# A change to a kernel

A Trainium2 kernel in raw Bass. Each change is traced through the code before it is run; then its result is given, and at the end why.

## The inputs

From the reference program:

~~~python
kernel_name = 'mk_prb_d1_jaxref_r8_c63ea5'
~~~

The reference program's inputs, by name, type and shape:

~~~text
L0_attn_x: float32 [4, 1024, 128]
L0_attn_W_attn: float32 [128, 384]
L0_attn_b_attn: float32 [384]
L0_attn_W_proj: float32 [128, 128]
L0_attn_b_proj: float32 [128]
L0_attn_score_gain: float32 []
L0_ffn_gate_w: float32 [128, 8]
L0_ffn_gate_b: float32 [8]
L0_ffn_w1: float32 [8, 128, 256]
L0_ffn_b1: float32 [8, 256]
L0_ffn_w2: float32 [8, 128, 256]
L0_ffn_b2: float32 [8, 256]
L0_ffn_wg: float32 [8, 256, 256]
L0_ffn_bg: float32 [8, 256]
L0_ffn_w3: float32 [8, 256, 128]
L0_ffn_b3: float32 [8, 128]
~~~

## The kernel

This version passes the check below. Parts that the changes do not touch are left out, as marked.

~~~python
from contextlib import ExitStack
import concourse.bass as bass
from concourse import mybir
F32 = mybir.dt.float32
BF16 = mybir.dt.bfloat16
I32 = mybir.dt.int32
ALU = mybir.AluOpType
ACT = mybir.ActivationFunctionType
AX = mybir.AxisListType.X
P = 128
LN_EPS = 1e-5
SMALL = 1e-6
HUGE = 1e30
TINY = 1e-37
HALF = 512
TERMS = ((0, 3, 0), (3, 5, 1), (5, 6, 2))
NK = 6
VW = 10
SUM_R, SUM_U = 8, 9
def wait(engine, semaphore, value):
    if isinstance(value, int) and value <= 0:
        return
    engine.wait_ge(semaphore, value)
def layer_kernel(nc, x, w_attn, b_attn, w_proj, b_proj, score_gain, gate_w, gate_b,
                 w1, b1, w2, b2, wg, bg, w3, b3, out):
    B, T, C = x.shape
    E, _, F = w1.shape
    H = 16
    D = C // H
    N = B * T
    NT = N // P
    TB = T // P
    assert C == P and D == 8 and F == 2 * P
    TOPK = 2
    NX = -(-(N * TOPK + E * (P - 1)) // P)
    NX += -NX % 4
    XW = C + 2
    NQ = B * H // 4
    CH = T // HALF
    STEPS = [(c, j) for c in range(CH) for j in range(TB) if P * j < HALF * (c + 1)]
    NS = len(STEPS)
    NH = 2 * NS
    LOW = [max(0, P * j - HALF * c) for c, j in STEPS]
    DIAG = [P * j >= HALF * c for c, j in STEPS]
    ND = 2 * sum(DIAG)
    masks_to = lambda y: y // NH * ND + sum(DIAG[z // 2] for z in range(y % NH + 1))
    PIECES, MCOLS = [], TB - 1
# ... lines 48 to 63 left out
    NP = len(PIECES)
    ENDS = [max(k for k in range(NS) if STEPS[k][0] == c) for c in range(CH)]
    LAST = [2 * max(k for k in range(NS) if STEPS[k][0] == c) + 1 for c in range(CH)]
    PLAN = ["V", "VA", "V", "VA", "V", "VA", "VA", "VA", "", "V", "", "", "V", "", "", "",
            "V", "VA", "V", "VA", "V", "VA", "VA", "VA"]
    PIECE_OF = [(h, e) for h in range(NH) for e in PLAN[h]]
    assert len(PIECE_OF) == NP
    R_POOL = {1, 3, 5, 7, 8, 10, 12, 14, 17, 19, 21, 23}
    RLAG, AVLAG = 2, 5
    NU, NW = 8, 8
    NSLOT, NPB = 5, 2
    QUAD_SLOTS = -(-4 * NS // NSLOT) * NSLOT
    slot_of = lambda n: n % (4 * NS) % NSLOT
    def slot_free(n):
        q, k = divmod(n, 4 * NS)
        v = q * QUAD_SLOTS + k - NSLOT
        return v // QUAD_SLOTS * 4 * NS + min(v % QUAD_SLOTS + 1, 4 * NS)
    def pieces_done(m, engine):
        q, k = divmod(m, NP)
        return q * sum(e == engine for _, e in PIECE_OF) + sum(e == engine for _, e in PIECE_OF[:k + 1])
    NE = B - 1
    MID = NQ // 2 - 1
    def by_pool(i, y):
        if isinstance(i, int) and (i == 0 and y < POOL_FROM or i > 0 and y < 0):
            return False
        return y % NH in R_POOL
    POOL_FROM = 2 * NH - 16
    DRAIN = ((0, 1), (2, 3), (4, 5))
    ROUTE_M, ROUTE_PLACES, ROUTE_STEPS = 13, 30, 33
    ctx = ExitStack()
    with ctx:
        def sb(name, shape, dt=F32):
            return ctx.enter_context(nc.sbuf_tensor(name, shape, dt))
        def sem(name):
            return ctx.enter_context(nc.semaphore(name))
        def dram(name, shape, dt=F32):
            return nc.dram_tensor(name, shape, dt, kind="Internal").ap()
        qk_d = dram("qk_stacked", [2, B * P, NK, T], BF16)
# ... lines 102 to 106 left out
        ys_d = dram("weighted_y", [N * TOPK + 4 * P, C])
        ident = sb("ident", [P, P])
        tri = sb("earlier", [P, P])
        ones = sb("ones", [P, P])
        causal = sb("causal", [P, P])
        usel = sb("usel", [P, VW])
        iota8 = sb("iota8", [P, E])
        iota_t = sb("iota_t", [P, NT])
        iota_x = sb("iota_x", [P, NX + 4])
        wa = sb("wa", [P, 3 * C])
        wgate = sb("wgate", [P, E])
        wp = sb("wp", [P, C])
        bq = sb("bq", [P, 1])
        bq_s = sb("bq_s", [P, 1])
        bv = sb("bv", [P, C])
        sel = sb("sel", [P, TB, C])
        bgate = sb("bgate", [P, E])
        bp = sb("bp", [P, C])
        gain = sb("gain", [P, 1])
        gsign = sb("gsign", [P, 4])
# ... lines 127 to 131 left out
        logit = sb("logit", [P, NT, E])
# ... lines 133 to 138 left out
        w12, wgs, w3s, b12, bgs, b3s = [weights.enter_context(nc.sbuf_tensor(name, shape, F32)) for name, shape in (
# ... lines 140 to 143 left out
        x_t = weights.enter_context(nc.sbuf_tensor("x_t", [P, NT, C], F32))
        qkf = x_t[:, :, :].rearrange("p n c -> p (n c)").rearrange("p (a s t) -> p a s t", a=2, s=2)
        early = weights.enter_context(ExitStack())
        xnb = [early.enter_context(nc.sbuf_tensor(f"xnb{i}", [P, TB, C], F32)) for i in range(2)]
        xnT = [early.enter_context(nc.sbuf_tensor(f"xnT{i}", [P, T], F32)) for i in range(2)]
        vb = [early.enter_context(nc.sbuf_tensor(f"vb{i}", [P, 4, TB, 4, VW], F32)) for i in range(2)]
        xnT_all = early.enter_context(nc.sbuf_tensor("xnT_all", [P, B, T], F32))
        early.close()
        parts = [weights.enter_context(nc.sbuf_tensor(f"parts{b}", [P, 2, 3, T], BF16)) for b in (0, 2)]
        weights.enter_context(nc.sbuf_tensor("rest_of_vb", [P, 2 * (TB * C + T + 4 * TB * 4 * VW) - 6 * T], F32))
        parts.append(weights.enter_context(nc.sbuf_tensor("parts3", [P, 2, 3, T], BF16)))
# ... lines 155 to 160 left out
        bank = [ctx.enter_context(nc.psum_tensor(f"bank{i}", [P, 2, HALF], F32)) for i in range(4)]
        c_pool, c_vec = sem("constants_pool"), sem("constants_vec")
        w_in, w_ffn = sem("small_weights_in"), sem("ffn_weights_in")
        x_in, w_late = [sem("x_in0"), sem("x_in1")], sem("late_weights_in")
        xn_ready = [sem("xn_ready_vec"), sem("xn_ready_pool")]
        s_gain = sem("gain_sign")
        ln_v, ln_s = sem("ln_vector"), sem("ln_sqrt")
        xnb_ready, tr_done, xnT_ready = sem("xnb_ready"), sem("xn_transposed"), sem("xnT_ready")
        xnT_kept = sem("xnT_kept")
        q_mm, k_mm, v_mm, g_mm = sem("q_mm"), sem("k_mm"), sem("v_mm"), sem("gate_mm")
        qk_f = sem("qk_float_ready")
        v_ev, lg_ev, k_mean, m_mm = sem("v_evacuated"), sem("logits_evacuated"), sem("k_mean"), sem("k_mean_mm")
        part_a, part_b = sem("part_rounded"), sem("second_part_rounded_vec")
        part_v, part_p = [[sem(f"{n}_{e}") for e in ("pool", "vec")] for n in ("part_rest", "last_part_rounded")]
        part_out = [sem(f"parts_stored{b}") for b in range(B)]
        v_out = [sem("v_stored0"), sem("v_stored1")]
        route, r_mm, r_exp = sem("route"), sem("route_mm"), sem("route_exp")
        z_out, row_end, xs_out = sem("xs_emptied"), sem("row_ends"), sem("xs_scattered")
        qk_in = [sem("quad_in0"), sem("quad_in1")]
# ... lines 180 to 195 left out
        B_POOL = 2
# ... lines 197 to 200 left out
        def tmp(name, shape, dt=F32):
            return phase.enter_context(nc.sbuf_tensor(name, shape, dt))
# ... lines 203 to 215 left out
        phase.enter_context(nc.sbuf_tensor("before_rest", [P, NU * 2 * HALF], F32))
# ... lines 217 to 220 left out
        U = [tmp(f"U{i}", [P, 2, HALF]) for i in range(NU)]
        W = [tmp(f"W{i}", [P, 2, HALF]) for i in range(NW)]
# ... lines 223 to 226 left out
        QS = [tmp(f"QS{i}", [P, 2, T], BF16) for i in range(2)]
        KS = [tmp(f"KS{i}", [P, 4, T], BF16) for i in range(2)]
        VS = [tmp(f"VS{i}", [P, TB, 4, VW]) for i in range(2)]
# ... lines 230 to 239 left out
        sg = [tmp(f"sg{i}", [P, F]) for i in range(2)]
        sT = [tmp(f"sT{i}", [P, 2, P]) for i in range(2)]
        mrow, sums, fw = tmp("mrow", [P, NE, H, TB]), tmp("sums", [P, 2, NE, P]), tmp("fw", [P, 3, NE * P])
        phase.close()
        x_v = x.rearrange("b (t p) c -> p (b t) c", p=P)
        out_v = out.rearrange("b (t p) c -> p (b t) c", p=P)
        flat = [bk[:, :, :].rearrange("p a n -> p (a n)") for bk in bank]
        row = lambda v: v.rearrange("(a n) -> a n", a=1)
        s_q = s_d.rearrange("k (q g) t -> q k g t", g=4)
        v_bias = bv[:, :].unsqueeze(1).to_broadcast([P, TB, C])
        qk_q = qk_d.rearrange("s (q hh r d) k t -> s q r (d k) hh t", hh=2, r=2, d=D)
        def rows_of(ap, n):
            return ap.to_broadcast([P, n])
        score = lambda n: bank[slot_of(n) // 2][:, slot_of(n) % 2, :]
        piece = lambda m: bank[2 + m % NPB][:, 1, :]
        def piece_sums(engine, bs, to, quads):
            for e in "VA":
                engine.wait_ge(p_used[e], pieces_done(NP * quads - 1, e))
            by_n = msum[:, :, :, :].rearrange("p (b q) g n -> p n b (q g)", b=B)
            for n in range(TB):
                if n == TB - 1:
                    engine.memset(to[:, :, :, n], 0.0).then_inc(m_row, 1)
                elif TB - 1 + n < MCOLS:
                    engine.tensor_tensor(to[:, :, :, n], by_n[:, n, bs, :], by_n[:, TB - 1 + n, bs, :], ALU.add).then_inc(m_row, 1)
                else:
                    engine.tensor_copy(to[:, :, :, n], by_n[:, n, bs, :]).then_inc(m_row, 1)
        rounds = [x for b in range(B + 1) for x in ((b, 0), (b - 1, 1)) if 0 <= x[0] < B and x[0] < B - 2 * x[1]]
        rounded = lambda b, n, s: 2 * rounds.index((b, n)) + 2 - s
        def take_off(engine, b, s, n):
            e, par = divmod(b, 2)
            if n == 0:
                engine.wait_ge(part_a, rounded(b, 0, s))
                if e:
                    engine.wait_ge(part_p[0], 2 * par + 2 - s)
                engine.tensor_tensor(rest[par][:, s, :], qkf[:, par, s, :], parts[b][:, s, 0, :], ALU.subtract).then_inc(part_v[e], 1)
            else:
                engine.wait_ge(part_b if e else part_a, 2 * par + 2 - s if e else rounded(b, 1, s))
                engine.wait_ge(part_v[e], 2 * par + 2 - s)
                engine.tensor_tensor(parts[b][:, s, 2, :], rest[par][:, s, :], parts[b][:, s, 1, :],
                                     ALU.subtract).then_inc(part_p[e], 1)
        def experts(engine, t):
            at = 4 * (t - 1) if not isinstance(t, int) or t else 0
            return nc.values_load_multi_w_load_instructions(
                te[0:1, at:at + 8] if isinstance(at, int) else te[0:1, bass.ds(at, 8)], engines=[engine],
                min_val=0, max_val=E - 1, skip_runtime_bounds_check_because="te is a minimum with E - 1")[1]
        block = ctx.enter_context(nc.Block())
        @block.sync
        def _(sp):
# ... lines 288 to 292 left out
            for k in range(4):
                sp.dma_start(empty_rows[:, :, k, :], xt4[:, k:k + 1, :].to_broadcast([P, NX // 4, XW])).then_inc(z_out, 16)
            with sp.Fori(0, B // 2) as i:
                for par in range(2):
                    sp.wait_ge(v_ev, i * 2 + par + 3)
                    for hq in range(4):
                        sp.dma_start(v_d[i * 8 + par * 4 + hq].rearrange("p t n -> p (t n)"),
                                     vb[par][:, hq].rearrange("p t g n -> p (t g n)")).then_inc(v_out[par], 16)
            def load_quad(q, par):
                for r in range(2):
                    rows = slice(64 * r, 64 * r + NK * D)
                    sp.dma_start(QS[par][rows, :, :], qk_q[0, q, r]).then_inc(qk_in[par], 16)
                    sp.dma_start(KS[par][rows, r::2, :], qk_q[1, q, r]).then_inc(qk_in[par], 16)
                sp.dma_start(VS[par][:, :, :, :].rearrange("p t g n -> p t (g n)"), v_d[q]).then_inc(qk_in[par], 16)
            def store_quad(q, i, par):
                sp.wait_ge(acc_ev, (q + 1) * CH)
                for k, at in enumerate((SUM_R, SUM_U)):
                    sp.dma_start(s_q[q, k], yq[par][at::32, :, :].rearrange("g c n -> g (c n)")).then_inc(s_out[par], 16)
                for g in range(4):
                    sp.dma_start(y_d[q * 4 + g], yq[par][32 * g:32 * g + D, :, :].rearrange("p c n -> p (c n)"),
                                 ).then_inc(y_out[par], 16)
            for b in range(B):
                of_b = parts[b]
                for n in range(3):
                    for s in (1, 0):
                        if n < 2:
                            wait(sp, *((part_a, rounded(b, n, s)) if n == 0 or b < B // 2 else (part_b, 2 * (b % 2) + 2 - s)))
                        else:
                            sp.wait_ge(part_p[b // 2], 2 * (b % 2) + 2 - s)
# ... lines 322 to 332 left out
            def next_quad(i, par):
                store_quad(i * 2 + par, i, par)
                sp.wait_ge(u_used, i * (2 * NH) + (par + 1) * NH)
                load_quad(i * 2 + (par + 2), par)
# ... lines 337 to 345 left out
            for to, v, n in ((b12[:, :, 0:F], b1, F), (b12[:, :, F:2 * F], b2, F), (bgs[:, :, :], bg, F), (b3s[:, :, :], b3, C)):
                sp.dma_start(to, v.rearrange("(a e) n -> a e n", a=1).to_broadcast([P, E, n])).then_inc(w_ffn, 16)
            with sp.Fori(1, MID - 1) as i:
                for par in range(2):
# ... lines 350 to 354 left out
            def ffn_sp(i, k):
                wait(sp, f["tx"], i - 3)
                sp.dma_start(xt[k][:, :], xs_t[i]).then_inc(fx[k], 16)
            for i in range(8):
                ffn_sp(i, i % 4)
            def load_y(b):
                sp.dma_start(yT[b][:, :], y_d[b * H:(b + 1) * H].rearrange("h d t -> (h d) t")).then_inc(y_in[b], 16)
            def ffn_tiles_sp(lo, hi):
                with sp.Fori(lo, hi) as t:
                    for k in range(4):
                        ffn_sp(t * 4 + k, k)
# ... lines 366 to 413 left out
            def store(lo, hi):
                sp.dma_start(out_v[:, lo:hi, :], xr[:, lo:hi, :]).then_inc(res_out, 16)
# ... lines 416 to 425 left out
        def _(pool):
            pool.memset(ident[:, :], 0.0).then_inc(c_pool, 1)
            pool.memset(tri[:, :], 0.0).then_inc(c_pool, 1)
            pool.memset(ones[:, :], 1.0).then_inc(c_pool, 1)
            pool.memset(sel[:, :, :], 0.0).then_inc(c_pool, 1)
            pool.memset(xt4[:, :, :], 0.0).then_inc(c_pool, 1)
# ... lines 432 to 451 left out
            with pool.Fori(0, B // 2) as i:
                at = bass.ds(i * 2 * TB + TB, TB)
                of_row = lambda k: lnw[:, k, at].unsqueeze(2).to_broadcast([P, TB, C])
                pool.tensor_tensor(xn[:, at, :], x_t[:, at, :], of_row(4), ALU.subtract).then_inc(xn_ready[1], 1)
                pool.wait_ge(xn_ready[1], i * 2 + 1)
                pool.tensor_tensor(xn[:, at, :], xn[:, at, :], of_row(3), ALU.mult).then_inc(xn_ready[1], 1)
            for par in range(2):
                pool.memset(QS[par][:, :, :], 0.0).then_inc(c_pool, 1)
# ... lines 460 to 464 left out
            pool.wait_ge(z_out, 16 * 4)
            pool.wait_ge(route, ROUTE_STEPS)
            for k in range(TOPK):
                wait(pool, xs_out, 16 * k * NT)
# ... lines 469 to 499 left out
            def x_and_bias(b):
                pool.wait_ge(x_again, 16)
                pool.wait_ge(w_late, 48)
                some = xr[:, b * TB:(b + 1) * TB, :]
                pool.tensor_tensor(some, some, bp[:, :].unsqueeze(1).to_broadcast([P, TB, C]), ALU.add).then_inc(res_x, 1)
            def times_scale(b):
                pool.wait_ge(y_in[b], 16)
                pool.wait_ge(sc_in[b], 16)
                pool.tensor_tensor(yT[b][:, :], yT[b][:, :], scale[b][:, :], ALU.mult).then_inc(yn_ready, 1)
# ... lines 509 to 523 left out
            pool.wait_ge(res_y, NE)
            for b in range(B_POOL):
                tiles = slice(b * TB, (b + 1) * TB)
                pool.wait_ge(gathered[b], 16 * TOPK)
                for k in range(TOPK):
                    wait(pool, res_p, b * TOPK + k)
                    pool.tensor_tensor(xr[:, tiles, :], xr[:, tiles, :], gat[:, k, tiles, :], ALU.add).then_inc(res_p, 1)
        @block.scalar
        def _(act):
            act.dma_start(wa[:, :], w_attn).then_inc(w_in, 16)
            act.dma_start(gain[:, :], rows_of(score_gain, 1)).then_inc(w_in, 16)
            act.dma_start(bq[:, :], b_attn[0:C].rearrange("(p a) -> p a", a=1)).then_inc(w_in, 16)
            act.dma_start(bv[:, :], rows_of(row(b_attn[2 * C:3 * C]), C)).then_inc(w_in, 16)
            act.dma_start(wgate[:, :], gate_w).then_inc(w_in, 16)
            act.dma_start(bgate[:, :], rows_of(row(gate_b), E)).then_inc(w_late, 16)
            act.dma_start(wp[:, :], w_proj).then_inc(w_late, 16)
            act.dma_start(bp[:, :], rows_of(row(b_proj), C)).then_inc(w_late, 16)
            act.wait_ge(ln_v, 3 * B + 1)
            act.activation(lnw[:, 1, :], lnw[:, 0, :], ACT.Sqrt).then_inc(ln_s, 1)
            act.wait_ge(w_in, 16 * 5)
            act.activation(gsign[:, 0:1], gain[:, :], ACT.Sign).then_inc(s_gain, 1)
            act.activation(gsign[:, 1:2], gain[:, :], ACT.Abs).then_inc(s_gain, 1)
            act.wait_ge(s_gain, 1)
            act.activation(bq_s[:, :], bq[:, :], ACT.Copy, scale=gsign[:, 0:1]).then_inc(s_gain, 1)
            act.wait_ge(s_gain, 3)
            with act.Fori(0, B // 2) as i:
                for par in range(2):
                    act.wait_ge(xn_ready[par], i * (1 + par) + (1 + par))
                    act.copy(xnb[par][:, :, :], xn[:, bass.ds(i * 2 * TB + par * TB, TB), :]).then_inc(xnb_ready, 1)
                for par in range(2):
                    act.wait_ge(tr_done, i * 2 + par + 1)
                    act.activation(xnT[par][:, :], flat[par], ACT.Identity,
                                   accum_out=ksum[:, bass.ds(i * 2 + par, 1)]).then_inc(xnT_ready, 1)
                for par in range(2):
                    act.wait_ge(g_mm, i * 2 + par + 1)
                    act.copy(logit[:, bass.ds(i * 2 * TB + par * TB, TB), :].rearrange("p t e -> p (t e)"),
                             bank[par][:, 0, 0:TB * E]).then_inc(lg_ev, 1)
                for par in range(2):
                    act.wait_ge(xnT_ready, i * 2 + par + 1)
                    act.copy(xnT_all[:, bass.ds(i * 2 + par, 1), :].rearrange("p a t -> p (a t)"),
                             xnT[par][:, :]).then_inc(xnT_kept, 1)
            for b, n in rounds:
                par = b % 2
                if (b, n) == (B - 1, 0):
                    act.wait_ge(route, ROUTE_PLACES)
                    act.activation(rs[:, 5, :], rs[:, 4, :], ACT.Exp).then_inc(r_exp, 1)
                if n == 0:
                    act.wait_ge(m_mm, b + 1)
                    act.activation(k_off[:, par:par + 1], bank[2][:, 0, 0:1], ACT.Copy, scale=-1.0 / T).then_inc(k_mean, 1)
                    act.wait_ge(k_mm, b + 1)
                    act.wait_ge(k_mean, b + 1)
                    act.activation(qkf[:, par, 1, :], flat[0], ACT.Identity, bias=k_off[:, par:par + 1]).then_inc(qk_f, 1)
                    act.wait_ge(q_mm, b + 1)
                    act.activation(qkf[:, par, 0, :], flat[1], ACT.Identity,
                                   scale=gsign[:, 0:1], bias=bq_s[:, 0:1]).then_inc(qk_f, 1)
                    for stored in v_out:
                        act.wait_ge(stored, 64 * min(b, B // 2) + 1)
                for s in (1, 0):
                    if n == 0:
                        act.wait_ge(qk_f, 2 * b + 4 - s)
                    else:
                        act.wait_ge(part_v[b // 2], 2 * par + 2 - s)
                    act.copy(parts[b][:, s, n, :], rest[par][:, s, :] if n else qkf[:, par, s, :]).then_inc(part_a, 1)
            act.wait_ge(route, ROUTE_STEPS)
            def attention_act(i, first, drain, xs=range(2 * NH)):
                for x in xs:
# ... lines 590 to 616 left out
                    if z % NH in LAST and not ((z < 0 and first) or (z >= 0 and drain)):
# ... lines 618 to 621 left out
                        if not (isinstance(q, int) and q < 2):
                            act.wait_ge(y_out[z // NH % 2], 64 * (i + z // NH // 2) + z // NH % 2)
                            act.wait_ge(s_out[z // NH % 2], 32 * (i + z // NH // 2) + z // NH % 2)
                        act.copy(yq[z // NH % 2][:, STEPS[z % NH // 2][0], :], bank[3][:, 0, :]).then_inc(acc_ev, 1)
            def msum_at(q, g, col):
                return msum[:, q, g, col:col + 1] if isinstance(q, int) else msum[:, bass.ds(q, 1), g, col]
# ... lines 628 to 630 left out
            def ffn_act(i, par, lo, hi):
                o = 1 - par
                if lo >= 0 and hi > 0:
                    act.wait_ge(f["tx"], i + 1)
                    wait(act, f["mx"], i - 1)
                    act.copy(xT[par][:, :], bank[0][:, 0, 0:P]).then_inc(f["cx"], 1)
                if lo >= 2 and hi > -2:
                    act.wait_ge(f["tz"], i - 1)
                    wait(act, f["mg"], i - 3)
                    act.copy(zT[par][:, :, :].rearrange("p a n -> p (a n)"), bank[1][:, 0, 0:F]).then_inc(f["cz"], 1)
                if lo >= 3 and hi > -3:
                    act.wait_ge(f["bg"], i - 2)
                    wait(act, f["ts"], i - 4)
                    act.activation(sg[o][:, :], gb[o][:, :], ACT.Silu).then_inc(f["sl"], 1)
                if lo >= 4 and hi > -4:
                    act.wait_ge(f["ts"], i - 3)
                    wait(act, f["my"], i - 5)
                    act.copy(sT[par][:, :, :].rearrange("p a n -> p (a n)"), bank[2][:, 0, 0:F]).then_inc(f["cs"], 1)
            for i in range(8):
                if i < len(DRAIN):
# ... lines 651 to 658 left out
            attention_act(MID, True, False)
            attention_act(MID + 1, False, True)
        @block.tensor
        def _(pe):
            pe.wait_ge(c_pool, 13)
            pe.wait_ge(w_in, 16 * 5)
            with pe.Fori(0, B // 2) as i:
                for par in range(2):
                    pe.wait_ge(xnb_ready, i * 2 + par + 1)
                    for t in range(TB):
                        last = pe.transpose(flat[par][:, t * P:(t + 1) * P], xnb[par][:, t, :], ident[:, :])
                    last.then_inc(tr_done, 1)
                for par in range(2):
                    pe.wait_ge(xnT_ready, i * 2 + par + 1)
                    for t in range(TB):
                        last = pe.matmul(bank[par][:, 0, t * E:(t + 1) * E], xnT[par][:, t * P:(t + 1) * P], wgate[:, :],
                                         start=True, stop=True)
                    last.then_inc(g_mm, 1)
                for par in range(2):
                    pe.wait_ge(v_ev, i * 2 + par + 1)
                    for t in range(TB):
                        last = pe.matmul(flat[2 + par][:, t * P:(t + 1) * P], xnT[par][:, t * P:(t + 1) * P],
                                         wa[:, 2 * C:3 * C], start=True, stop=True)
                    last.then_inc(v_mm, 1)
            def k_and_q(b):
                pe.wait_ge(xnT_kept, b + 1)
                for s, done in ((1, k_mm), (0, q_mm)):
                    pe.wait_ge(qk_f, b * 2 + 2 - s)
                    if s == 1:
                        pe.matmul(bank[2][:, 0, 0:1], wa[:, C:2 * C], ksum[:, bass.ds(b, 1)],
                                  start=True, stop=True).then_inc(m_mm, 1)
                    for c in range(CH):
                        last = pe.matmul(bank[1 - s][:, c, :], wa[:, s * C:(s + 1) * C],
                                         xnT_all[:, bass.ds(b, 1), c * HALF:(c + 1) * HALF].rearrange("p a t -> p (a t)"),
                                         start=True, stop=True)
                    last.then_inc(done, 1)
            pe.wait_ge(v_ev, B + 2)
            pe.wait_ge(lg_ev, B)
            k_and_q(0)
            k_and_q(1)
            pe.wait_ge(route, ROUTE_M)
            m_all = rt[4][:, :, :].rearrange("p t e -> p (t e)")
            pe.matmul(bank[3][:, 0, 0:NT * E], tri[:, :], m_all, start=True, stop=True).then_inc(r_mm, 1)
            pe.matmul(bank[3][:, 1, 0:NT * E], ones[:, :], m_all, start=True, stop=True).then_inc(r_mm, 1)
            with pe.Fori(2, B) as b:
                k_and_q(b)
            def attention_pe(i, first, drain, xs=range(2 * NH)):
                for x in xs:
                    par, h = divmod(x, NH)
                    if not drain:
                        c, j = STEPS[h // 2]
                        lo, p = LOW[h // 2], h % 2
                        if h == 0:
                            pe.wait_ge(qk_in[par], (i + 1) * (16 * 5))
                        for r in range(2):
                            wait(pe, w_done, i * (4 * NH) + slot_free(2 * x + r))
                            pe.matmul(score(2 * x + r)[:, 0:HALF - lo], KS[par][:, 2 * p + r, P * j:P * (j + 1)],
                                      QS[par][:, p, HALF * c + lo:HALF * (c + 1)], start=True, stop=True).then_inc(s_ready, 1)
                    for m, (at_h, e) in enumerate(PIECE_OF):
                        if not drain and at_h == h:
                            before = PIECE_OF[m - NPB][1]
                            wait(pe, p_used[before], i * pieces_done(2 * NP - 1, before)
                                 + pieces_done(par * NP + m - NPB, before))
                            at = 0
                            for g, n, k, w, _ in PIECES[m]:
                                last = pe.matmul(piece(m)[:, at:at + w], QS[par][:, g // 2, P * n:P * (n + 1)],
                                                 KS[par][:, g, k:k + w], start=True, stop=True)
                                at += w
                            last.then_inc(p_ready, 1)
                    y, z = x - AVLAG, x - AVLAG - 1
                    has_r = not ((y < 0 and first) or (y >= 0 and drain))
                    has_u = not ((z < 0 and first) or (z >= 0 and drain))
                    if has_r:
                        pe.wait_ge(r_ready[y % NW], i * (2 * NH // NW) + (y // NW + 1))
                    if has_u and z % NH not in LAST:
                        average(z, U[z % NU], True).then_inc(u_used, 1)
                    if has_r:
                        if STEPS[y % NH // 2][1] == 0 and y % 2 == 0:
                            wait(pe, acc_ev, i * (2 * CH) + (y // NH * CH + STEPS[y % NH // 2][0]))
                        average(y, W[y % NW], False).then_inc(r_used, 1)
                        if y % NH in LAST:
                            average(y, U[y % NU], True).then_inc(u_used, 1)
            def average(y, src, of_u):
                c, j = STEPS[y % NH // 2]
                lo = LOW[y % NH // 2]
                for r in range(2):
                    g = y % 2 * 2 + r
                    last = pe.matmul(bank[3][32 * g:32 * g + VW, 0, lo:HALF],
                                     usel[:, :] if of_u else VS[y // NH % 2][:, j, g, :], src[:, r, 0:HALF - lo],
                                     start=(j == 0 and not of_u), stop=(y % NH // 2 in ENDS and of_u),
                                     skip_group_check=True)
                return last
            pe.wait_ge(route, ROUTE_STEPS)
            pe.wait_ge(qk_f, 2 * B + 2)
            attention_pe(0, True, False)
# ... lines 754 to 806 left out
            def ffn_tiles_pe(lo, hi):
                with pe.Fori(lo, hi) as t:
                    es = experts(mybir.EngineType.PE, t)
                    for k in range(4):
                        ffn_pe(t * 4 + k, t, k, 9, 1, lambda back: es[k - back + 5])
# ... lines 812 to 849 left out
        def _(vec):
            vec.memset(usel[:, :], 0.0).then_inc(c_vec, 1)
            vec.memset(msum[:, :, :, :], 0.0).then_inc(c_vec, 1)
            for par in range(2):
                vec.memset(vb[par][:, :, :, :, :], 0.0).then_inc(c_vec, 1)
            vec.wait_ge(c_vec, 4)
            vec.memset(usel[:, SUM_U:SUM_U + 1], 1.0).then_inc(c_vec, 1)
            for par in range(2):
                vec.memset(vb[par][:, :, :, :, SUM_R], 1.0).then_inc(v_out[par], 1)
                vec.memset(gate_v[:, :], 0.0).then_inc(v_ev, 1)
                vec.wait_ge(v_ev, par + 1)
                vec.memset(rest[par][:, 0, 0:1], 0.0).then_inc(qk_f, 1)
            for n, stored in enumerate((y_out, s_out)):
                vec.memset(k_off[:, n:n + 1], 0.0).then_inc(stored[1], 1)
            with vec.Fori(0, B // 2) as i:
                for par in range(2):
# ... lines 866 to 875 left out
                    vec.wait_ge(ln_v, i * 6 + 3 * par + 2)
                    vec.tensor_copy(mv[:, bass.ds(first, TB), :], mvb[:, :, :]).then_inc(ln_v, 1)
            vec.wait_ge(ln_v, 3 * B)
            vec.tensor_scalar(lnw[:, 0, :], mv[:, :, 1], LN_EPS, None, ALU.add).then_inc(ln_v, 1)
            vec.wait_ge(ln_s, 1)
            vec.reciprocal(lnw[:, 2, :], lnw[:, 1, :]).then_inc(ln_v, 1)
            vec.wait_ge(ln_v, 3 * B + 2)
            vec.tensor_tensor(lnw[:, 3, :], lnw[:, 0, :], lnw[:, 2, :], ALU.mult).then_inc(ln_v, 1)
            vec.wait_ge(ln_v, 3 * B + 3)
            vec.tensor_tensor(lnw[:, 4, :], lnw[:, 3, :], lnw[:, 1, :], ALU.add).then_inc(ln_v, 1)
            vec.wait_ge(ln_v, 3 * B + 4)
            vec.reciprocal(lnw[:, 2, :], lnw[:, 4, :]).then_inc(ln_v, 1)
# ... lines 888 to 890 left out
            vec.tensor_copy(lnw[:, 4, :], mv[:, :, 0]).then_inc(ln_v, 1)
            vec.wait_ge(ln_v, 3 * B + 7)
            with vec.Fori(0, B // 2) as i:
                for t in range(TB):
                    at = bass.ds(i * 2 * TB + t, 1)
                    last = vec.tensor_scalar(xn[:, at, :].rearrange("p a c -> p (a c)"),
                                             x_t[:, at, :].rearrange("p a c -> p (a c)"),
                                             lnw[:, 4, at], lnw[:, 3, at], ALU.subtract, ALU.mult)
                last.then_inc(xn_ready[0], 1)
            vec.wait_ge(w_in, 16 * 5)
            with vec.Fori(0, B // 2) as i:
                for par in range(2):
                    vec.wait_ge(v_mm, i * 2 + par + 1)
                    vec.wait_ge(v_out[par], i * 64 + 1)
                    for hq in range(4):
                        heads = lambda ap: ap[:, :, hq * 4 * D:(hq + 1) * 4 * D].rearrange("p t (g d) -> p t g d", d=D)
                        last = vec.tensor_tensor(vb[par][:, hq, :, :, 0:D], heads(flat[2 + par].rearrange("p (t c) -> p t c", c=C)),
                                                 heads(v_bias), ALU.add)
                    last.then_inc(v_ev, 1)
            steps = [0]
            def chain(*instructions):
                steps[0] += 1
                instructions[-1].then_inc(route, 1)
                vec.wait_ge(route, steps[0])
            by_e = lambda v: v.unsqueeze(2).to_broadcast([P, NT, E])
            e_of = iota8[:, :].unsqueeze(1).to_broadcast([P, NT, E])
            vec.wait_ge(c_pool, 13)
            vec.wait_ge(lg_ev, B)
            vec.wait_ge(w_late, 48)
            chain(vec.tensor_tensor(logit[:, :, :], logit[:, :, :], bgate[:, :].unsqueeze(1).to_broadcast([P, NT, E]), ALU.add))
            chain(vec.tensor_reduce(rs[:, 0, :], logit[:, :, :], AX, ALU.max))
            chain(vec.tensor_tensor(rt[0][:, :, :], logit[:, :, :], by_e(rs[:, 0, :]), ALU.is_equal))
            chain(vec.tensor_tensor(rt[1][:, :, :], rt[0][:, :, :], e_of, ALU.mult))
            chain(vec.tensor_reduce(rs[:, 1, :], rt[1][:, :, :], AX, ALU.min))
            chain(vec.tensor_tensor(rt[2][:, :, :], e_of, by_e(rs[:, 1, :]), ALU.is_equal))
            chain(vec.scalar_tensor_tensor(rt[0][:, :, :], rt[2][:, :, :], -HUGE, logit[:, :, :], ALU.mult, ALU.add))
            chain(vec.tensor_reduce(rs[:, 2, :], rt[0][:, :, :], AX, ALU.max))
            chain(vec.tensor_tensor(rt[1][:, :, :], rt[0][:, :, :], by_e(rs[:, 2, :]), ALU.is_equal))
            chain(vec.tensor_tensor(rt[3][:, :, :], rt[1][:, :, :], e_of, ALU.mult))
            chain(vec.tensor_reduce(rs[:, 3, :], rt[3][:, :, :], AX, ALU.min))
            chain(vec.tensor_tensor(rt[5][:, :, :], e_of, by_e(rs[:, 3, :]), ALU.is_equal),
                  vec.tensor_tensor(rs[:, 4, :], rs[:, 2, :], rs[:, 0, :], ALU.subtract))
            chain(vec.tensor_tensor(rt[4][:, :, :], rt[2][:, :, :], rt[5][:, :, :], ALU.add))
            assert steps[0] == ROUTE_M, steps
            vec.wait_ge(r_mm, 2)
            total = bank[3][:, 1, 0:NT * E].rearrange("p (t e) -> p t e", e=E)
            chain(vec.tensor_copy(rt[0][:, :, :], total))
            a, b_ = rt[0], rt[1]
            k = 1
            while k < NT:
                chain(vec.tensor_copy(b_[:, 0:k, :], a[:, 0:k, :]),
                      vec.tensor_tensor(b_[:, k:, :], a[:, k:, :], a[:, 0:NT - k, :], ALU.add))
                a, b_, k = b_, a, 2 * k
            upto, free = a, b_
            rank = bank[3][:, 0, 0:NT * E].rearrange("p (t e) -> p t e", e=E)
            chain(vec.tensor_tensor(rc[:, :, :], upto[:, NT - 1, :].unsqueeze(2).to_broadcast([P, E, NT]),
                                    iota_t[:, :].unsqueeze(1).to_broadcast([P, E, NT]), ALU.is_gt),
                  vec.tensor_tensor(rt[3][:, :, :], rank, upto[:, :, :], ALU.add))
            chain(vec.tensor_reduce(rce[:, 0, :], rc[:, :, :], AX, ALU.add),
                  vec.tensor_tensor(free[:, :, :], rt[3][:, :, :], total, ALU.subtract))
            a, k = 0, 1
            for b_ in (1, 2, 3):
                chain(vec.tensor_copy(rce[:, b_, 0:k], rce[:, a, 0:k]),
                      vec.tensor_tensor(rce[:, b_, k:], rce[:, a, k:], rce[:, a, 0:E - k], ALU.add))
# ... lines 955 to 968 left out
            def parts_of(b):
                for s in (1, 0):
                    take_off(vec, b, s, 0)
                for s in (1, 0):
                    vec.wait_ge(part_v[1], 2 * (b % 2) + 2 - s)
                    vec.tensor_copy(parts[b][:, s, 1, :], rest[b % 2][:, s, :]).then_inc(part_b, 1)
                for s in (1, 0):
                    take_off(vec, b, s, 1)
# ... lines 977 to 984 left out
            def attention_vec(i, masks=0):
                def mask(x):
                    if 0 <= x < masks and DIAG[x % NH // 2]:
                        vec.wait_ge(w_done, i * (4 * NH) + 2 * (x + 1))
                        vec.tensor_tensor(W[x % NW][:, :, 0:P], W[x % NW][:, :, 0:P],
                                          causal[:, :].unsqueeze(1).to_broadcast([P, 2, P]), ALU.mult).then_inc(w_mask, 1)
                for x in range(2 * NH):
                    par, h = divmod(x, NH)
# ... lines 993 to 1021 left out
            def ffn_vec(i, t, k, lo, hi, expert):
                par, o = k % 2, 1 - k % 2
                at_6 = bass.ds(i - 6, 1) if not isinstance(i, int) else slice(i - 6, i - 5)
                if lo >= 1 and hi > -1:
                    e = expert(1)
                    vec.wait_ge(f["mx"], i)
                    vec.tensor_tensor(xb[o][:, :], bank[0][:, 1, :], b12[:, bass.ds(e, 1), :].rearrange("p a n -> p (a n)"),
                                      ALU.add).then_inc(f["bx"], 1)
                    vec.wait_ge(f["bx"], i)
                    wait(vec, f["tz"], i - 2)
                    vec.tensor_tensor(zb[o][:, :], xb[o][:, 0:F], xb[o][:, F:2 * F], ALU.mult).then_inc(f["z"], 1)
                if lo >= 3 and hi > -3:
# ... lines 1034 to 1036 left out
                    vec.tensor_tensor(gb[o][:, :], bank[1][:, 1, 0:F], bgs[:, bass.ds(e, 1), :].rearrange("p a n -> p (a n)"),
                                      ALU.add).then_inc(f["bg"], 1)
                if lo >= 6:
                    vec.wait_ge(f["by"], i - 5)
# ... lines 1041 to 1043 left out
                if lo >= 5 and hi > -5:
# ... lines 1045 to 1047 left out
                    vec.tensor_tensor(yb[k - 1][:, :], bank[2][:, 1, 0:C], b3s[:, bass.ds(e, 1), :].rearrange("p a n -> p (a n)"),
                                      ALU.add).then_inc(f["by"], 1)
            es = experts(mybir.EngineType.DVE, 0)
            for i in range(8):
                ffn_vec(i, i // 4, i % 4, i, 1, lambda back: es[i - back + 1])
            def ffn_tiles_vec(lo, hi):
                with vec.Fori(lo, hi) as t:
                    es = experts(mybir.EngineType.DVE, t)
                    for k in range(4):
                        ffn_vec(t * 4 + k, t, k, 9, 1, lambda back: es[k - back + 5])
            def scales(at, ms, sums, fw):
                vec.tensor_tensor(fw[:, 1, :], sums[:, 1, :], ms, ALU.add).then_inc(fin_v, 1)
                vec.wait_ge(fin_v, at + 1)
                vec.tensor_scalar(fw[:, 2, :], fw[:, 1, :], 2.0 / T, SMALL, ALU.mult, ALU.add).then_inc(fin_v, 1)
                vec.wait_ge(fin_v, at + 2)
                vec.scalar_tensor_tensor(fw[:, 1, :], fw[:, 2, :], gsign[:, 3:4], fw[:, 2, :], ALU.mult, ALU.mult).then_inc(fin_v, 1)
                vec.wait_ge(fin_v, at + 3)
                vec.tensor_tensor(fw[:, 2, :], fw[:, 1, :], fw[:, 1, :], ALU.mult).then_inc(fin_v, 1)
                vec.wait_ge(fin_v, at + 4)
                vec.scalar_tensor_tensor(fw[:, 1, :], fw[:, 2, :], SMALL, sums[:, 0, :], ALU.mult, ALU.add).then_inc(fin_v, 1)
                vec.wait_ge(fin_v, at + 5)
                vec.tensor_scalar(fw[:, 2, :], fw[:, 1, :], TINY, None, ALU.max).then_inc(fin_v, 1)
                vec.wait_ge(fin_v, at + 6)
                vec.reciprocal(fw[:, 0, :], fw[:, 2, :]).then_inc(fin_v, 1)
            es = experts(mybir.EngineType.DVE, 2)
# ... lines 1073 to 1082 left out
            for b in range(NE):
# ... lines 1084 to 1088 left out
                some = xr[:, b * TB:(b + 1) * TB, :]
                vec.tensor_tensor(some, flat[3].rearrange("p (t c) -> p t c", c=C), some, ALU.add).then_inc(res_y, 1)
            es = experts(mybir.EngineType.DVE, NX // 4)
            for i in range(NX, NX + 6):
# ... lines 1093 to 1095 left out
            for k in range(TOPK):
                for b in range(B_POOL, B):
# ... lines 1098 to 1100 left out
                    tiles = slice(b * TB, (b + 1) * TB)
                    vec.tensor_tensor(xr[:, tiles, :], xr[:, tiles, :], gat[:, k, tiles, :], ALU.add).then_inc(res_v, 1)
            vec.wait_ge(sums_in, 16 * (2 + 2 + 4))
            vec.wait_ge(ms_t, 2)
# ... lines 1105 to 1107 left out
            for c in range(CH):
                vec.wait_ge(rb_mm, c + 1)
                half = slice(c * HALF, (c + 1) * HALF)
                vec.tensor_tensor(yT_l[:, half], yT_l[:, half], flat[1][:, half], ALU.mult).then_inc(yn_ready, 1)
            for c in range(CH):
                vec.wait_ge(proj, NE + c + 1)
                some = xr[:, NE * TB + c * TB // CH:NE * TB + (c + 1) * TB // CH, :]
                vec.tensor_tensor(some, bank[2][:, c, :].rearrange("p (t c) -> p t c", c=C), some, ALU.add).then_inc(res_y, 1)
_INS = ["L0_attn_x", "L0_attn_W_attn", "L0_attn_b_attn", "L0_attn_W_proj", "L0_attn_b_proj", "L0_attn_score_gain",
        "L0_ffn_gate_w", "L0_ffn_gate_b", "L0_ffn_w1", "L0_ffn_b1", "L0_ffn_w2", "L0_ffn_b2", "L0_ffn_wg",
        "L0_ffn_bg", "L0_ffn_w3", "L0_ffn_b3"]
def kernel(**inputs):
# ... lines 1120 to 1124 left out
    for name in _INS:
# ... lines 1126 to 1129 left out
        args.append(nc.dram_tensor("in_" + name, a.shape, mybir.dt.from_np(a.dtype), kind="ExternalInput").ap())
    shape = np.asarray(inputs["L0_attn_x"]).shape
    args.append(nc.dram_tensor("out", shape, F32, kind="ExternalOutput").ap())
# ... lines 1133 to 1136 left out
~~~

## The check

Each version is built for the chip and then run in the instruction-level simulator with its race detector on. The run must end, and the outputs must be finite and agree with the reference within bounds. A version can fail by a data race, a semaphore race, a deadlock, NaN or inf, wrong values, a read of memory that it has not written, or a refusal by the build. The simulator fills memory that was never written with NaN and refuses most reads of bytes that still belong to an earlier tile.

## Change 1, to the kernel above

~~~diff
--- before.py
+++ after.py
@@ -113,8 +113,7 @@
         iota8 = sb("iota8", [P, E])
         iota_t = sb("iota_t", [P, NT])
         iota_x = sb("iota_x", [P, NX + 4])
-        wa = sb("wa", [P, 3 * C])
-        wgate = sb("wgate", [P, E])
+        wa = sb("wa", [P, 3 * C + E])
         wp = sb("wp", [P, C])
         bq = sb("bq", [P, 1])
         bq_s = sb("bq_s", [P, 1])
@@ -167,7 +166,7 @@
         ln_v, ln_s = sem("ln_vector"), sem("ln_sqrt")
         xnb_ready, tr_done, xnT_ready = sem("xnb_ready"), sem("xn_transposed"), sem("xnT_ready")
         xnT_kept = sem("xnT_kept")
-        q_mm, k_mm, v_mm, g_mm = sem("q_mm"), sem("k_mm"), sem("v_mm"), sem("gate_mm")
+        q_mm, k_mm, v_mm = sem("q_mm"), sem("k_mm"), sem("v_mm")
         qk_f = sem("qk_float_ready")
         v_ev, lg_ev, k_mean, m_mm = sem("v_evacuated"), sem("logits_evacuated"), sem("k_mean"), sem("k_mean_mm")
         part_a, part_b = sem("part_rounded"), sem("second_part_rounded_vec")
@@ -246,6 +245,11 @@
         flat = [bk[:, :, :].rearrange("p a n -> p (a n)") for bk in bank]
         row = lambda v: v.rearrange("(a n) -> a n", a=1)
         s_q = s_d.rearrange("k (q g) t -> q k g t", g=4)
+        VG = C + E
+        in_bank = HALF // VG
+        v_banks = lambda par: [(t, min(in_bank, TB - t), (bank[par][:, 0, :], bank[par][:, 1, :], bank[2][:, par, :])[t // in_bank])
+                               for t in range(0, TB, in_bank)]
+        v_tiles = lambda at, n: at[:, 0:n * VG].rearrange("p (t c) -> p t c", c=VG)
         v_bias = bv[:, :].unsqueeze(1).to_broadcast([P, TB, C])
         qk_q = qk_d.rearrange("s (q hh r d) k t -> s q r (d k) hh t", hh=2, r=2, d=D)
         def rows_of(ap, n):
@@ -530,11 +534,11 @@
                     pool.tensor_tensor(xr[:, tiles, :], xr[:, tiles, :], gat[:, k, tiles, :], ALU.add).then_inc(res_p, 1)
         @block.scalar
         def _(act):
-            act.dma_start(wa[:, :], w_attn).then_inc(w_in, 16)
+            act.dma_start(wa[:, 0:3 * C], w_attn).then_inc(w_in, 16)
             act.dma_start(gain[:, :], rows_of(score_gain, 1)).then_inc(w_in, 16)
             act.dma_start(bq[:, :], b_attn[0:C].rearrange("(p a) -> p a", a=1)).then_inc(w_in, 16)
             act.dma_start(bv[:, :], rows_of(row(b_attn[2 * C:3 * C]), C)).then_inc(w_in, 16)
-            act.dma_start(wgate[:, :], gate_w).then_inc(w_in, 16)
+            act.dma_start(wa[:, 3 * C:], gate_w).then_inc(w_in, 16)
             act.dma_start(bgate[:, :], rows_of(row(gate_b), E)).then_inc(w_late, 16)
             act.dma_start(wp[:, :], w_proj).then_inc(w_late, 16)
             act.dma_start(bp[:, :], rows_of(row(b_proj), C)).then_inc(w_late, 16)
@@ -555,9 +559,10 @@
                     act.activation(xnT[par][:, :], flat[par], ACT.Identity,
                                    accum_out=ksum[:, bass.ds(i * 2 + par, 1)]).then_inc(xnT_ready, 1)
                 for par in range(2):
-                    act.wait_ge(g_mm, i * 2 + par + 1)
-                    act.copy(logit[:, bass.ds(i * 2 * TB + par * TB, TB), :].rearrange("p t e -> p (t e)"),
-                             bank[par][:, 0, 0:TB * E]).then_inc(lg_ev, 1)
+                    act.wait_ge(v_mm, i * 2 + par + 1)
+                    for t, n, at in v_banks(par):
+                        last = act.copy(logit[:, bass.ds(i * 2 * TB + (par * TB + t), n), :], v_tiles(at, n)[:, :, C:VG])
+                    last.then_inc(lg_ev, 1)
                 for par in range(2):
                     act.wait_ge(xnT_ready, i * 2 + par + 1)
                     act.copy(xnT_all[:, bass.ds(i * 2 + par, 1), :].rearrange("p a t -> p (a t)"),
@@ -665,20 +670,16 @@
             with pe.Fori(0, B // 2) as i:
                 for par in range(2):
                     pe.wait_ge(xnb_ready, i * 2 + par + 1)
+                    pe.wait_ge(v_ev, i * 2 + par + 1)
                     for t in range(TB):
                         last = pe.transpose(flat[par][:, t * P:(t + 1) * P], xnb[par][:, t, :], ident[:, :])
                     last.then_inc(tr_done, 1)
                 for par in range(2):
                     pe.wait_ge(xnT_ready, i * 2 + par + 1)
-                    for t in range(TB):
-                        last = pe.matmul(bank[par][:, 0, t * E:(t + 1) * E], xnT[par][:, t * P:(t + 1) * P], wgate[:, :],
-                                         start=True, stop=True)
-                    last.then_inc(g_mm, 1)
-                for par in range(2):
-                    pe.wait_ge(v_ev, i * 2 + par + 1)
-                    for t in range(TB):
-                        last = pe.matmul(flat[2 + par][:, t * P:(t + 1) * P], xnT[par][:, t * P:(t + 1) * P],
-                                         wa[:, 2 * C:3 * C], start=True, stop=True)
+                    for t, n, at in v_banks(par):
+                        for k in range(n):
+                            last = pe.matmul(at[:, k * VG:(k + 1) * VG], xnT[par][:, (t + k) * P:(t + k + 1) * P],
+                                             wa[:, 2 * C:3 * C + E], start=True, stop=True)
                     last.then_inc(v_mm, 1)
             def k_and_q(b):
                 pe.wait_ge(xnT_kept, b + 1)
@@ -902,10 +903,11 @@
                 for par in range(2):
                     vec.wait_ge(v_mm, i * 2 + par + 1)
                     vec.wait_ge(v_out[par], i * 64 + 1)
-                    for hq in range(4):
-                        heads = lambda ap: ap[:, :, hq * 4 * D:(hq + 1) * 4 * D].rearrange("p t (g d) -> p t g d", d=D)
-                        last = vec.tensor_tensor(vb[par][:, hq, :, :, 0:D], heads(flat[2 + par].rearrange("p (t c) -> p t c", c=C)),
-                                                 heads(v_bias), ALU.add)
+                    heads = lambda ap, hq: ap[:, :, hq * 4 * D:(hq + 1) * 4 * D].rearrange("p t (g d) -> p t g d", d=D)
+                    for t, n, at in v_banks(par):
+                        for hq in range(4):
+                            last = vec.tensor_tensor(vb[par][:, hq, t:t + n, :, 0:D], heads(v_tiles(at, n), hq),
+                                                     heads(v_bias[:, 0:n, :], hq), ALU.add)
                     last.then_inc(v_ev, 1)
             steps = [0]
             def chain(*instructions):
~~~

### Trace

1. The diff, in order.
 - `wa` grows to [P, 3*C + E], and `wgate` goes.
 - Semaphore `g_mm` goes.
 - New names: `VG = C + E`, `in_bank`, `v_banks`, `v_tiles`. They cover `bank[par]` halves 0 and 1, and `bank[2][:, par, :]`.
 - ACT DMAs: `w_attn` into `wa[:, 0:3*C]`, `gate_w` into `wa[:, 3*C:]`.
 - The ACT logit copy waits on `v_mm` and reads columns C:VG of each group.
 - PE: a new `v_ev` wait before the transposes. The gate matmuls and their loop go, and the V matmuls become 136 wide.
 - DVE: V evacuation reads the new groups, `vb[par][:, hq, t:t + n, :, 0:D]`.

2. Shapes. `flat[par]` is 1024 columns and receives TB transposes of 128. `HALF` is 512. With T = 1024, TB = 8 and CH = 2. `iota8` of [P, E] points to E = 8. VG = 136 and in_bank = 512 // 136 = 3. `range(0, 8, 3)` gives t = 0, 3, 6 with n = 3, 3, 2 and tuple indices 0, 1, 2. The widest group takes 3 * 136 = 408 columns, 1632 bytes, inside a 2 KiB bank. Each matmul output stays in one bank.

3. Operands. The moving operand `wa[:, 2 * C:3 * C + E]` is columns 256 to 391, width 136, matching the output. Columns 256-383 come from the `w_attn` DMA and 384-391 from the `gate_w` DMA. Both still increment `w_in`, five DMAs in all, and PE has `pe.wait_ge(w_in, 16 * 5)`. `k_and_q` reads `wa[:, s * C:(s + 1) * C]` for s = 0, 1, which is unmoved. SBUF does not grow: 384 + 8 columns become 392.

4. Access patterns. `v_tiles(at, n)[:, :, C:VG]` is [P, n, 8], and the logit destination is [P, n, 8] from tile 2i*8 + par*8 + t. For i = 1, par = 1, t = 6 that is tiles 30-31. DVE takes [P, n, 4, 8] on the output, the PSUM input and the sliced `v_bias`. Only one DVE input is in PSUM. All writes go to SBUF.

5. Does `start=True` three times in one bank spoil earlier columns? It clears bits, not data, and no output here is accumulated again. The old code also placed several complete groups in a bank. The values stand.

6. The removed gate block took the wait on `xnT_ready`, which remains at the merged loop. The V loop's `pe.wait_ge(v_ev, i * 2 + par + 1)` moved ahead of the transposes. Two memsets of `gate_v` bring `v_ev` to 2 before the loop. Trip i = 0 needs 1 and 2, so it passes. Trip i = 1, par = 0 needs 3, reached when DVE has emptied batch 0. Par = 1 needs 4, after batch 1. The last trip, i = B/2 - 1, needs B - 1 and B. The transposes therefore wait for DVE's reads of `bank[par]`, and the later writes of `bank[2][:, par, :]` follow the same wait.

7. Is ACT's logit read also finished before the next transpose? PE has no `lg_ev` wait inside the loop. It waits `xnb_ready` >= 3 for batch 2, and that increment is on an ACT copy queued behind the logit copies of trip 0. The Trainium skill (ScalarE in the PSUM and TensorE pages) calls this queue strict FIFO. FIFO issue alone does not state completion, but the `xnb_ready` increment is attached to that later ACT copy and fires at its completion, which in a strict FIFO queue comes after the logit copies. The old logit read of `bank[par][:, 0, ...]` had the identical dependency, so nothing new is introduced there. For `bank[2][:, par, :]` the same chain holds, with an extra `xnT_ready` hop.

8. Can the loop stall? ACT waits `v_mm` = 1, which PE posts after `xnT_ready` = 1. DVE waits `v_mm` = 1 and `v_out[0]` >= 1, the memset's increment. Trip 1 of DVE needs `v_out[0]` >= 65. SP posts four stores of 16 after `v_ev` >= 3, and DVE made that 3 itself. PE's new wait for 3 asks only DVE's batch 0, which needs nothing from PE's trip 1. There is no cycle.

9. Who reads the new banks once `v_mm` rises? ACT:
 `act.wait_ge(v_mm, i * 2 + par + 1)` then `act.copy(logit[...], v_tiles(at, n)[:, :, C:VG])`.
 DVE:
 `vec.wait_ge(v_mm, i * 2 + par + 1)` then `vec.tensor_tensor(vb[par][:, hq, t:t + n, :, 0:D], heads(v_tiles(at, n), hq), ...)`.
 With i = 0, par = 0 both are released by the same increment, and both start at t = 0, `bank[0][:, 0, :]`, on all 128 partitions. ACT reads columns 128-135, 264-271 and 400-407. DVE reads 0-31, 136-167 and 272-303 for hq = 0. The bytes are disjoint; the bank and all four quadrants are the same.

10. Does another wait separate them? ACT's waits in this loop are `xn_ready[par]`, `tr_done`, `v_mm` and `xnT_ready`. DVE's other wait is `v_out[par]`, 1 at i = 0. `lg_ev` is waited by DVE only at the routing stage with value B, and ACT has no `v_ev` wait. Nothing orders the two engines. DVE may arrive late or early from its xn loop, but on trip 0 it finishes xn batches while ACT needs `xn_ready[1]` from Pool, so arrival before `v_mm` is plausible. For par = 1 the same meeting occurs on `bank[1][:, 0, :]`.

11. Is a pair of reads a fault? The Trainium skill's PSUM page says that any two different engines among TensorE, ScalarE and VectorE on one bank and quadrant at once raise PSUM_COLLISION, ScalarE read with VectorE read included, even at disjoint columns, and that colliding readers mostly get wrong data. Before the change the logits lay in `bank[par]` and V in `flat[2 + par]`, so these two evacuations never shared a bank. In the printed FFN lines too, ACT reads half 0 and DVE half 1. Whether the detector reports a pair of reads is not shown. A detector of byte conflicts with a write would stay silent.

12. Remaining places. `k_and_q(0)` writes banks 0-2 after `v_ev` >= B + 2 and `lg_ev` >= B, which cover both readers. Routing uses `bank[3]`, now idle earlier. The omitted lines might name `wgate` or `g_mm`; nothing printed does.

13. Weighing. Shapes, values, counts and slot reuse hold. The one fault found is the unordered pair of ACT and DVE accesses to one PSUM bank and quadrant, met first at `v_mm` = 1 and repeated for each batch. It breaks the hardware rule of bank exclusivity, and the check counts a PSUM bank conflict as a race. The forecast is a bank conflict, with real doubt because both accesses are reads.

Verdict before the run: it fails with a data race (chance of passing: 45 in 100).

### Result

The version failed with a data race.

~~~text
PsumBankConflict: PSUM bank conflict (core 0): DVE READ(bank0) and the earlier Activation READ(bank0) both use PSUM bank 0, partitions 0-31, and nothing orders them: the earlier instruction is Activation instruction #17 and engine DVE is only synchronized with Activation instructions through #15.
Prior Instruction I-1896 : ACT TensorCopy out=[dt.float32@logit_set:R[Activation_tmp_1901][[256, 128], [1, 24]]] in=[dt.float32@bank0_set+128:[[1024, 128], [136, 3], [1, 8]]] 
Current Instruction I-7962 : DVE TensorTensor wait:S[v_stored0]>=R[DVE_tmp_7959] out=[dt.float32@vb0_set:[[1280, 128], [10, 12], [1, 8]]] in=[dt.float32@bank0_set:[[1024, 128], [136, 3], [1, 32]], dt.float32@bv_set:[[128, 128], [0, 3], [1, 32]]] op=AluOpType.add 
~~~

## Why change 1 failed

Another version passed the same check. Against the failing version (the hunks that bear on the fault; 5 others are left out):

~~~diff
--- before.py
+++ after.py
@@ -559,11 +559,6 @@
                     act.activation(xnT[par][:, :], flat[par], ACT.Identity,
                                    accum_out=ksum[:, bass.ds(i * 2 + par, 1)]).then_inc(xnT_ready, 1)
                 for par in range(2):
-                    act.wait_ge(v_mm, i * 2 + par + 1)
-                    for t, n, at in v_banks(par):
-                        last = act.copy(logit[:, bass.ds(i * 2 * TB + (par * TB + t), n), :], v_tiles(at, n)[:, :, C:VG])
-                    last.then_inc(lg_ev, 1)
-                for par in range(2):
                     act.wait_ge(xnT_ready, i * 2 + par + 1)
                     act.copy(xnT_all[:, bass.ds(i * 2 + par, 1), :].rearrange("p a t -> p (a t)"),
                              xnT[par][:, :]).then_inc(xnT_kept, 1)
@@ -898,6 +893,7 @@
                                              x_t[:, at, :].rearrange("p a c -> p (a c)"),
                                              lnw[:, 4, at], lnw[:, 3, at], ALU.subtract, ALU.mult)
                 last.then_inc(xn_ready[0], 1)
+            vec.wait_ge(w_late, 48)
             vec.wait_ge(w_in, 16 * 5)
             with vec.Fori(0, B // 2) as i:
                 for par in range(2):
@@ -905,6 +901,8 @@
                     vec.wait_ge(v_out[par], i * 64 + 1)
                     heads = lambda ap, hq: ap[:, :, hq * 4 * D:(hq + 1) * 4 * D].rearrange("p t (g d) -> p t g d", d=D)
                     for t, n, at in v_banks(par):
+                        vec.tensor_tensor(logit[:, bass.ds(i * 2 * TB + (par * TB + t), n), :], v_tiles(at, n)[:, :, C:VG],
+                                          bgate[:, :].unsqueeze(1).to_broadcast([P, n, E]), ALU.add).then_inc(lg_ev, 1)
                         for hq in range(4):
                             last = vec.tensor_tensor(vb[par][:, hq, t:t + n, :, 0:D], heads(v_tiles(at, n), hq),
                                                      heads(v_bias[:, 0:n, :], hq), ALU.add)
@@ -917,9 +915,7 @@
             by_e = lambda v: v.unsqueeze(2).to_broadcast([P, NT, E])
             e_of = iota8[:, :].unsqueeze(1).to_broadcast([P, NT, E])
             vec.wait_ge(c_pool, 13)
-            vec.wait_ge(lg_ev, B)
-            vec.wait_ge(w_late, 48)
-            chain(vec.tensor_tensor(logit[:, :, :], logit[:, :, :], bgate[:, :].unsqueeze(1).to_broadcast([P, NT, E]), ALU.add))
+            vec.wait_ge(lg_ev, B * len(v_banks(0)))
             chain(vec.tensor_reduce(rs[:, 0, :], logit[:, :, :], AX, ALU.max))
             chain(vec.tensor_tensor(rt[0][:, :, :], logit[:, :, :], by_e(rs[:, 0, :]), ALU.is_equal))
             chain(vec.tensor_tensor(rt[1][:, :, :], rt[0][:, :, :], e_of, ALU.mult))
~~~

Change 1 puts each tile's V columns and gate columns side by side in one PSUM bank, then lets two engines empty it. ACT runs `act.wait_ge(v_mm, i * 2 + par + 1)` and copies `v_tiles(at, n)[:, :, C:VG]`. DVE runs `vec.wait_ge(v_mm, i * 2 + par + 1)` and reads columns from 0 of the same `at`. One increment releases both. DVE's other wait, `v_out[par]` (`v_stored0` in the message), says nothing about ACT.

The message names the pair: I-1896 reads `bank0_set+128` as [136, 3], [1, 8], and I-7962 reads `bank0_set` as [136, 3], [1, 32]. DVE is synchronized with Activation only through #15, and the read is #17. The bytes are disjoint and both accesses are reads. The deciding rule, in the message and in the Trainium skill's PSUM page, goes by bank and quadrant, whatever the bytes.

In the passing kernel, logits lay in `bank[par]` and V in `flat[2 + par]`, so these two reads never shared a bank.

The repair deletes the ACT copy and has DVE read the gate columns itself, adding `bgate` on the way, after a moved `vec.wait_ge(w_late, 48)`. With one reader left the fault is cured, not hidden. On a chip, overlapping reads of this kind raise `PSUM_COLLISION` and mostly return wrong data; whether these two overlap in time there was not run.

The trace in hindsight. Steps 9 to 11 decided it: the same `v_mm` increment, no wait between ACT and DVE, one bank and all quadrants. The message shows the very columns of step 9, first logit offset 128 and DVE start 0.

The result settles the doubt of step 11, "Whether the detector reports a pair of reads is not shown": it does. It also confirms the sizes assumed in step 2: stride 136 gives E = 8, and the `vb` row of 1280 = 4 * TB * 4 * 10 gives TB = 8.

Step 7 leaned on ACT queue order for the logit read against the next transposes. The run stopped before testing that, and the repair removes that ACT read. Step 12 left the omitted lines open; the build reached simulation. The trace named no second fault.

To carry over. When a change packs two results into one PSUM bank to save matmuls, list every engine that empties the bank and look for a wait between each pair. Disjoint columns and read-only access do not excuse ScalarE and VectorE from being ordered on the same bank and quadrant.
